# A change to a kernel

A Trainium2 kernel in raw Bass. Each change is traced through the code before it is run; then its result is given, and at the end why.

## The inputs

From the reference program:

~~~python
kernel_name = 'mk_flamingo_gated_d1_seqx_r8_e623b3'
~~~

The reference program's inputs, by name, type and shape:

~~~text
x: float32 [64, 128, 128]
ctx_1024: float32 [64, 120, 128]
g_xattn: float32 [1]
g_ffn: float32 [1]
L0_xattn_W_out: float32 [128, 128]
L0_xattn_b_out: float32 [128]
L0_ffn_ln_w: float32 [128]
L0_ffn_ln_b: float32 [128]
L0_ffn_router_w: float32 [128, 8]
L0_ffn_gate_w: float32 [8, 128, 256]
L0_ffn_up_w: float32 [8, 128, 256]
L0_ffn_down_w: float32 [8, 256, 128]
L0_ffn_sh_gate: float32 [128, 256]
L0_ffn_sh_up: float32 [128, 256]
L0_ffn_sh_down: float32 [256, 128]
~~~

## The kernel

This version passes the check below. Parts that the changes do not touch are left out, as marked.

~~~python
from contextlib import ExitStack
import concourse.bass as bass
from concourse import mybir
ALU = mybir.AluOpType
ACT = mybir.ActivationFunctionType
F32 = mybir.dt.float32
BF16 = mybir.dt.bfloat16
I32 = mybir.dt.int32
AX_X = mybir.AxisListType.X
P = 128
EPS = 1e-5
GROUP = 4
RING = 4
def flamingo_kernel(nc, x, ctx_in, g_xattn, g_ffn, w_out, b_out, ln_w, ln_b, router_w,
                    gate_w, up_w, down_w, sh_gate, sh_up, sh_down, out):
    B, S, H = x.shape
    K = ctx_in.shape[1]
    E, _, I = gate_w.shape
    assert S == P and H == P and B % (GROUP * RING) == 0 and I == 2 * P
    GROUPS = B // GROUP
    PAIRS = GROUPS // 2
    PT = 2 * GROUP
    TOKENS = B * S
    CHUNKS = I // P
    REGION = TOKENS + P
    TILES = TOKENS // P + E
    assert TILES % RING == 0
    Z_SCALE, MEAN, VAR, SCORE, TOKEN = H, H + 1, H + 2, H + 3, H + 4
    ROW = H + 5
    NO_TOKEN = 1 << 20
    CONSTS = 10
    scratch = nc.dram_tensor("sorted_rows", [E * REGION + P, ROW], F32).ap()
    out_rows = out.rearrange("b s h -> (b s) h")
    x_v = x.rearrange("b s h -> s b h")
    ctx_v = ctx_in.rearrange("b k h -> k b h")
    with ExitStack() as stack:
        def sb(name, shape, dt=F32):
            return stack.enter_context(nc.sbuf_tensor(name, shape, dt))
        def sem(name):
            return stack.enter_context(nc.semaphore(name))
        banks = [stack.enter_context(nc.psum_tensor(f"bank{i}", [P, 512], F32)) for i in range(8)]
        ident = sb("ident", [P, P])
        ones = sb("ones", [P, P], BF16)
        before = sb("before", [P, P], BF16)
        expert_rev = sb("expert_rev", [P, E])
        half_powers = sb("half_powers", [P, 3, GROUP])
        gates = sb("gates", [P, 2])
        tanh_g = sb("tanh_g", [P, 2])
        w_out_sb = sb("w_out_sb", [P, H])
# ... lines 50 to 59 left out
        x_sb = sb("x_sb", [P, RING, GROUP, H])
        ctx_sb = sb("ctx_sb", [P, RING, GROUP, H])
        x_st = sb("x_st", [P, GROUP, 6])
        x_mv = sb("x_mv", [P, GROUP, 2])
        x_ve = sb("x_ve", [P, GROUP])
        x_rs = sb("x_rs", [P, 2, GROUP])
        n1 = sb("n1", [P, 2, GROUP, H])
        n1T = sb("n1T", [P, GROUP * P])
        ctxT = sb("ctxT", [P, GROUP * K])
# ... lines 69 to 71 left out
        row_inv = sb("row_inv", [P, GROUP])
        probsT = sb("probsT", [P, GROUP * P])
        vals = sb("vals", [P, 2, GROUP * H])
        x1 = sb("x1", [P, GROUP, H])
        z_st = sb("z_st", [P, GROUP, 6])
        z_pw_in = sb("z_pw_in", [P, 3, GROUP])
        z_pw = sb("z_pw", [P, 2, 3, GROUP])
        z_t = sb("z_t", [P, GROUP])
        rows = sb("rows", [P, RING * GROUP, ROW])
        rows_i = rows[:, :, :].bitcast(I32)
# ... lines 82 to 124 left out
        s_const = sem("s_const")
        s_const0 = sem("s_const0")
        s_small = sem("s_small")
        s_big = sem("s_big")
        s_tanh = sem("s_tanh")
        s_woT = sem("s_woT")
        s_wo = sem("s_wo")
        s_down = sem("s_down")
        x_in = [sem(f"x_in{i}") for i in range(RING)]
        c_in = [sem(f"c_in{i}") for i in range(RING)]
        s_xst, s_xmv, s_xve, s_xrs = sem("s_xst"), sem("s_xmv"), sem("s_xve"), sem("s_xrs")
        s_n1 = sem("s_n1")
        s_n1T_ps, s_ctxT_ps, s_n1T, s_ctxT = sem("s_n1T_ps"), sem("s_ctxT_ps"), sem("s_n1T"), sem("s_ctxT")
        s_sc, s_val_ps, s_val = sem("s_sc"), sem("s_val_ps"), sem("s_val")
        s_max, s_prob = sem("s_max"), sem("s_prob")
        s_pT_ps, s_pT, s_att = sem("s_pT_ps"), sem("s_pT"), sem("s_att")
        s_inv, s_x1, s_zst, s_zmv = sem("s_inv"), sem("s_x1"), sem("s_zst"), sem("s_zmv")
        s_zin, s_zpw, s_zt, s_zsc = sem("s_zin"), sem("s_zpw"), sem("s_zt"), sem("s_zsc")
        s_z, s_zT_ps, s_xfT, s_lg = sem("s_z"), sem("s_zT_ps"), sem("s_xfT"), sem("s_lg")
        s_lg_sb, s_lmax, s_hit, s_rev, s_best = sem("s_lg_sb"), sem("s_lmax"), sem("s_hit"), sem("s_rev"), sem("s_best")
        s_hot, s_rank, s_place, s_phit = sem("s_hot"), sem("s_rank"), sem("s_place"), sem("s_phit")
        s_free, s_posf, s_pos = sem("s_free"), sem("s_posf"), sem("s_pos")
        s_elg, s_elg1, s_score, s_token = sem("s_elg"), sem("s_elg1"), sem("s_score"), sem("s_token")
        sent = [sem(f"sent{i}") for i in range(RING)]
# ... lines 149 to 158 left out
        b_n1T, b_ctxT, b_sc, b_val, b_pT, b_att, b_zT, b_lg = banks
# ... lines 160 to 163 left out
        def after(u, c, least):
            return not isinstance(u, int) or RING * u + c >= least
        def run_steps(eng, step, last, first_looped, end_looped):
            for t in range(first_looped):
                step(0, t)
            with eng.Fori(first_looped // RING, end_looped // RING) as u:
                for c in range(RING):
                    step(u, c)
            for t in range(end_looped, last + 1):
                step(0, t)
        def live(u, c, count):
            return not isinstance(u, int) or 0 <= RING * u + c < count
        block = stack.enter_context(nc.Block())
        @block.sync
        def _(sp):
# ... lines 179 to 213 left out
            def load_tile(u, c):
# ... lines 215 to 219 left out
                at = sp.value_load(tile_row[0:1, bass.ds(k, 1)], min_val=0, max_val=E * REGION)
                sp.dma_start(srow[:, slot], scratch[bass.ds(at, P), :]).then_inc(r_in[slot], 16)
            for c in range(RING):
                load_tile(0, c)
# ... lines 224 to 227 left out
        def _(pool):
            pool.memset(ident[:, :], 0.0).then_inc(s_const0, 1)
            pool.memset(before[:, :], 1.0).then_inc(s_const0, 1)
            pool.memset(ones[:, :], 1.0).then_inc(s_const, 1)
            pool.memset(half_powers[:, :, :], -0.5).then_inc(s_const0, 1)
            pool.memset(onehot[:, :, :], 0.0).then_inc(s_const, 1)
            pool.memset(filling[:, :], 0.0).then_inc(s_const0, 1)
            pool.wait_ge(s_const0, 4)
            pool.affine_select(out=ident[:, :], in_=ident[:, :], compare_op=ALU.not_equal, fill=1.0,
                               base=0, pattern=[[-1, P]], channel_multiplier=1).then_inc(s_const, 1)
            pool.affine_select(out=before[:, :], in_=before[:, :], compare_op=ALU.is_gt, fill=0.0,
                               base=0, pattern=[[1, P]], channel_multiplier=-1).then_inc(s_const, 1)
            pool.memset(half_powers[:, 1, :], 0.5).then_inc(s_const, 1)
            pool.memset(filling_i[:, TOKEN:TOKEN + 1], NO_TOKEN).then_inc(s_const, 1)
            pool.iota(expert_rev[:, :], pattern=[[-1, E]], base=E, channel_multiplier=0,
                      allow_small_or_imprecise_dtypes=True).then_inc(s_const, 1)
            pool.iota(first_free[:, :], pattern=[[REGION, E]], base=0, channel_multiplier=0,
                      allow_small_or_imprecise_dtypes=True).then_inc(s_free, 1)
            pool.iota(region_at[:, :], pattern=[[REGION, E]], base=0, channel_multiplier=0,
                      allow_small_or_imprecise_dtypes=True).then_inc(s_const, 1)
            pool.iota(steps128[:, :], pattern=[[P, TOKENS // P]], base=0, channel_multiplier=0,
                      allow_small_or_imprecise_dtypes=True).then_inc(s_const, 1)
            pool.iota(tile_no[:, :], pattern=[[1, TILES]], base=0, channel_multiplier=0,
                      allow_small_or_imprecise_dtypes=True).then_inc(s_const, 1)
            pool.iota(rows_i[:, :, TOKEN:TOKEN + 1], pattern=[[P, RING * GROUP], [0, 1]], base=0,
                      channel_multiplier=1).then_inc(s_token, RING)
            pool.wait_ge(s_const, CONSTS)
            spare_reg = pool.alloc_register("spare_pool")
            pool.reg_mov(spare_reg, 0)
            def wait_reg(sem, count):
                if not isinstance(count, int):
                    count = pool.to_reg(count)
                    pool.wait_ge(s_const, CONSTS)
                pool.wait_ge(sem, count)
            def x_scale(u, c):
                g = RING * u + c
                wait_reg(s_xmv, g + 1)
                pool.tensor_scalar(x_ve[:, :], x_mv[:, :, 1], EPS, float(H), ALU.add, ALU.mult).then_inc(s_xve, 1)
                wait_reg(s_xve, g + 1)
                pool.tensor_tensor(x_rs[:, c % 2, :], x_ve[:, :], half_powers[:, 0, :], ALU.pow).then_inc(s_xrs, 1)
            def z_scale(u, c):
                g, slot = RING * u + c, c % RING
                wait_reg(s_zmv, g + 1)
                var = rows[:, GROUP * slot:GROUP * slot + GROUP, VAR]
                pool.tensor_scalar(z_pw_in[:, 0, :], var, 1.0 + EPS, EPS * EPS, ALU.mult, ALU.add).then_inc(s_zin, 1)
                pool.tensor_scalar(z_pw_in[:, 1, :], var, 1.0 + EPS, EPS * EPS, ALU.mult, ALU.add).then_inc(s_zin, 1)
                pool.tensor_scalar(z_pw_in[:, 2, :], var, EPS, None, ALU.add).then_inc(s_zin, 1)
                wait_reg(s_zin, 3 * (g + 1))
                pool.tensor_tensor(z_pw[:, c % 2], z_pw_in[:, :, :], half_powers[:, :, :], ALU.pow).then_inc(s_zpw, 1)
            def z_back(u, c):
                g, slot = RING * u + c, c % RING
                wait_reg(s_zpw, g + 1)
                pool.tensor_scalar(z_t[:, :], z_pw[:, c % 2, 2, :], tanh_g[:, 1:2], 1.0, ALU.mult, ALU.add).then_inc(s_zt, 1)
                wait_reg(s_zt, g + 1)
                pool.tensor_tensor(rows[:, GROUP * slot:GROUP * slot + GROUP, Z_SCALE], z_t[:, :],
                                   z_pw[:, c % 2, 1, :], ALU.mult).then_inc(s_zsc, 1)
            def scatter(u, c):
                g, slot = RING * u + c, c % RING
                p = 2 * u + c // 2
                wait_reg(s_pos, p + 1)
                wait_reg(s_score, p + 1)
                wait_reg(s_zsc, g + 1)
                wait_reg(s_token, g + 1)
                for j in range(GROUP):
                    pool.indirect_dma_start(
                        out=scratch, out_offset=bass.IndirectOffsetOnAxis(
                            ap=pos[:, (c // 2) % 2, (c % 2) * GROUP + j:(c % 2) * GROUP + j + 1], axis=0),
                        in_=rows[:, GROUP * slot + j, :], in_offset=None).then_inc(sent[slot], 16)
            def next_tokens(u, c):
                g, slot = RING * u + c, c % RING
                wait_reg(sent[slot], 16 * GROUP * (u + c // RING + 1))
                mine = rows_i[:, GROUP * slot:GROUP * slot + GROUP, TOKEN]
                pool.tensor_scalar(mine, mine, RING * GROUP * P, None, ALU.add).then_inc(s_token, 1)
            pool.wait_ge(s_tanh, 1)
            def step(u, c):
                if live(u, c - 2, GROUPS):
                    z_scale(u, c - 2)
                if live(u, c, GROUPS):
                    x_scale(u, c)
                if live(u, c - 2, GROUPS):
                    z_back(u, c - 2)
                if live(u, c - 6, GROUPS) and live(u, c - 2, GROUPS):
                    next_tokens(u, c - 6)
                if live(u, c - 5, GROUPS):
                    scatter(u, c - 5)
            for t in range(8):
                step(0, t)
            with pool.Fori(2, GROUPS // RING) as u:
                for c in range(RING):
                    step(u, c)
            for t in range(GROUPS, GROUPS + 5):
                step(0, t)
            def base_of(u, c):
                k, slot = RING * u + c, c % RING
                wait_reg(r_in[slot], 16 * (u + c // RING + 1))
                if after(u, c, RING):
                    wait_reg(s_res, k - RING + 1)
                    wait_reg(stored[slot], 16 * (u + c // RING))
                pool.tensor_copy(token[:, slot:slot + 1], srow_i[:, slot, TOKEN:TOKEN + 1]).then_inc(s_tok2, 1)
                pool.tensor_scalar(base[:, slot, :], srow[:, slot, 0:H], srow[:, slot, Z_SCALE:Z_SCALE + 1],
                                   srow[:, slot, MEAN:MEAN + 1], ALU.mult, ALU.add).then_inc(s_base, 1)
            def store(u, c):
                k, slot = RING * u + c, c % RING
# ... lines 331 to 336 left out
            def step2(u, c):
                if live(u, c, TILES):
                    base_of(u, c)
                if live(u, c - 2, TILES):
                    store(u, c - 2)
# ... lines 342 to 345 left out
        def _(act):
# ... lines 347 to 352 left out
            def copy_transposed(u, c):
                g = RING * u + c
                act.wait_ge(s_n1T_ps, g + 1)
                if after(u, c, 1):
                    act.wait_ge(s_sc, g)
                act.activation(n1T[:, :], b_n1T[:, :], ACT.Copy).then_inc(s_n1T, 1)
                act.wait_ge(s_ctxT_ps, g + 1)
                if after(u, c, 1):
                    act.wait_ge(s_val_ps, g)
                act.activation(ctxT[:, :], b_ctxT[:, 0:GROUP * K], ACT.Copy).then_inc(s_ctxT, 1)
            def affine(u, c):
                g = RING * u + c
                act.wait_ge(s_zT_ps, g + 1)
                if after(u, c, 1):
                    act.wait_ge(s_lg, g)
                act.activation(xfT[:, :], b_zT[:, :], ACT.Identity, bias=lnb[:, :], scale=lnw[:, :]).then_inc(s_xfT, 1)
            def copy_probs(u, c):
                g = RING * u + c
                act.wait_ge(s_pT_ps, g + 1)
                if after(u, c, 1):
                    act.wait_ge(s_att, g)
                act.activation(probsT[0:K, :], b_pT[0:K, :], ACT.Copy).then_inc(s_pT, 1)
            def softmax_exp(u, c):
                g = RING * u + c
                act.wait_ge(s_max, g + 1)
                if after(u, c, 1):
                    act.wait_ge(s_pT_ps, g)
                if after(u, c, 2):
                    act.wait_ge(s_inv, g - 1)
                for j in range(GROUP):
                    last = act.activation(probs[:, j, :], b_sc[:, j * K:(j + 1) * K], ACT.Exp,
                                          bias=neg_max[:, c % 2, j:j + 1],
                                          accum_out=row_sum[:, c % 2, j:j + 1])
                last.then_inc(s_prob, 1)
            def score_exp(u, c):
                p = 2 * u + c // 2
                act.wait_ge(s_lmax, p + 1)
                act.activation(exp_lg[:, :], lg_max[:, :], ACT.Exp, scale=-1.0).then_inc(s_elg, 1)
            def step(u, c):
                if live(u, c, GROUPS):
                    copy_transposed(u, c)
                if live(u, c - 2, GROUPS):
                    affine(u, c - 2)
                if live(u, c - 1, GROUPS):
                    copy_probs(u, c - 1)
                if live(u, c, GROUPS):
                    softmax_exp(u, c)
                if c % 2 == 0 and live(u, c - 4, GROUPS):
                    score_exp(u, c - 4)
            run_steps(act, step, GROUPS + 2, RING, GROUPS)
            act.wait_ge(s_big, 16 * 6)
            act.activation(down[:, :, :, :], down_raw[:, :, :, :], ACT.Copy, scale=tanh_g[:, 1:2]).then_inc(s_down, 1)
            def affine2(u, c):
                k = RING * u + c
                act.wait_ge(s_zT2_ps, k + 1)
                if after(u, c, 2):
                    act.wait_ge(s_gus, k - 1)
                act.activation(xfT2[:, c % 2], b_zT2[:, 0:P], ACT.Identity, bias=lnb[:, :],
                               scale=lnw[:, :]).then_inc(s_xfT2, 1)
            def silus(u, c):
                k, slot = RING * u + c, c % RING
                act.wait_ge(s_gur, k + 1)
                if after(u, c, 2):
                    act.wait_ge(s_hr, k - 1)
                act.activation(act_r[:, c % 2], b_gur[c % 2][:, 0:I], ACT.Silu,
                               scale=srow[:, slot, SCORE:SCORE + 1]).then_inc(s_ar, 1)
                act.wait_ge(s_gus, k + 1)
                if after(u, c, 2):
                    act.wait_ge(s_hs, k - 1)
                act.activation(act_s[:, c % 2], b_gus[c % 2][:, 0:I], ACT.Silu).then_inc(s_as, 1)
            def step2(u, c):
                if live(u, c, TILES):
                    affine2(u, c)
                if live(u, c - 1, TILES):
                    silus(u, c - 1)
            run_steps(act, step2, TILES, RING, TILES)
        @block.vector
        def _(dve):
            spare_reg = dve.alloc_register("spare_dve")
            dve.reg_mov(spare_reg, 0)
            def wait_reg(sem, count):
                if not isinstance(count, int):
                    count = dve.to_reg(count)
                    dve.wait_ge(s_const, CONSTS)
                dve.wait_ge(sem, count)
            def x_stats(u, c):
                g, slot = RING * u + c, c % RING
                dve.wait_ge(x_in[slot], 16 * (u + c // RING + 1))
                for j in range(GROUP):
                    last = dve.bn_stats(x_st[:, j, :], x_sb[:, slot, j, :])
                last.then_inc(s_xst, 1)
                wait_reg(s_xst, g + 1)
                for j in range(GROUP):
                    last = dve.bn_aggr(x_mv[:, j, :], x_st[:, j, :])
                last.then_inc(s_xmv, 1)
            def x_norm(u, c):
                g, slot = RING * u + c, c % RING
                dve.wait_ge(s_xrs, g + 1)
                if after(u, c, 2):
                    dve.wait_ge(s_n1T_ps, g - 1)
                for j in range(GROUP):
                    last = dve.tensor_scalar(n1[:, c % 2, j, :], x_sb[:, slot, j, :], x_mv[:, j, 0:1],
                                             x_rs[:, c % 2, j:j + 1], ALU.subtract, ALU.mult)
                last.then_inc(s_n1, 1)
            def score_max(u, c):
                g = RING * u + c
                dve.wait_ge(s_sc, g + 1)
                if after(u, c, 2):
                    dve.wait_ge(s_prob, g - 1)
                dve.tensor_reduce(neg_max[:, c % 2], b_sc[:, 0:GROUP * K].rearrange("p (j k) -> p j k", k=K),
                                  AX_X, ALU.max, negate=True).then_inc(s_max, 1)
            def value_bias(u, c):
                g = RING * u + c
                dve.wait_ge(s_val_ps, g + 1)
                if after(u, c, 2):
                    dve.wait_ge(s_att, g - 1)
                bias = bias_b[0:K, :].rearrange("p (a h) -> p a h", a=1).to_broadcast([K, GROUP, H])
                dve.tensor_tensor(vals[0:K, c % 2].rearrange("p (j h) -> p j h", h=H),
                                  b_val[0:K, :].rearrange("p (j h) -> p j h", h=H), bias, ALU.add).then_inc(s_val, 1)
            def residual(u, c):
                g, slot = RING * u + c, c % RING
                dve.wait_ge(s_prob, g + 1)
                dve.reciprocal(row_inv[:, :], row_sum[:, c % 2]).then_inc(s_inv, 1)
                dve.wait_ge(s_inv, g + 1)
                dve.wait_ge(s_att, g + 1)
                for j in range(GROUP):
                    last = dve.scalar_tensor_tensor(x1[:, j, :], b_att[:, j * H:(j + 1) * H], row_inv[:, j:j + 1],
                                                    x_sb[:, slot, j, :], ALU.mult, ALU.add)
                last.then_inc(s_x1, 1)
                dve.wait_ge(s_x1, g + 1)
                for j in range(GROUP):
                    last = dve.bn_stats(z_st[:, j, :], x1[:, j, :])
                last.then_inc(s_zst, 1)
                wait_reg(s_zst, g + 1)
                if after(u, c, RING):
                    wait_reg(sent[slot], 16 * GROUP * (u + c // RING))
                for j in range(GROUP):
                    last = dve.bn_aggr(rows[:, GROUP * slot + j, MEAN:VAR + 1], z_st[:, j, :])
                last.then_inc(s_zmv, 1)
            def z_norm(u, c):
                g, slot = RING * u + c, c % RING
                dve.wait_ge(s_zpw, g + 1)
                dve.wait_ge(s_zmv, g + 1)
                for j in range(GROUP):
                    at = GROUP * slot + j
                    last = dve.tensor_scalar(rows[:, at, 0:H], x1[:, j, :], rows[:, at, MEAN:MEAN + 1],
                                             z_pw[:, c % 2, 0, j:j + 1], ALU.subtract, ALU.mult)
                last.then_inc(s_z, 1)
            rev = expert_rev[:, :].rearrange("p (a e) -> p a e", a=1).to_broadcast([P, PT, E])
            def over_experts(v):
                return v.rearrange("p (t a) -> p t a", a=1).to_broadcast([P, PT, E])
            def choose(u, c):
                p = 2 * u + c // 2
                dve.wait_ge(s_lg, 2 * p + 2)
# ... lines 507 to 521 left out
            def positions(u, c):
# ... lines 523 to 533 left out
                dve.wait_ge(s_phit, p + 1)
                dve.tensor_reduce(pos_f[:, :], place_hit[:, :, :], AX_X, ALU.add).then_inc(s_posf, 1)
                dve.wait_ge(s_elg1, p + 1)
                half = PT * ((c // 2) % 2)
                dve.reciprocal(rows[:, half:half + PT, SCORE], exp_lg1[:, :]).then_inc(s_score, 1)
                dve.wait_ge(s_posf, p + 1)
                if after(u, c, RING):
                    for s in (c % RING, (c + 1) % RING):
                        dve.wait_ge(sent[s], 16 * GROUP * (u + c // RING))
                dve.tensor_copy(pos[:, (c // 2) % 2, :], pos_f[:, :]).then_inc(s_pos, 1)
            dve.wait_ge(s_const, CONSTS)
            dve.wait_ge(s_wo, 2)
            def step(u, c):
                routed = c % 2 == 1 and live(u, c - 5, GROUPS)
                if routed:
                    choose(u, c - 5)
                if live(u, c - 1, GROUPS):
                    score_max(u, c - 1)
                    value_bias(u, c - 1)
                if live(u, c - 2, GROUPS):
                    residual(u, c - 2)
                if live(u, c, GROUPS):
                    x_stats(u, c)
                if routed:
                    positions(u, c - 5)
                if live(u, c - 2, GROUPS):
                    z_norm(u, c - 2)
                if live(u, c, GROUPS):
                    x_norm(u, c)
            for t in range(8):
                step(0, t)
            with dve.Fori(2, GROUPS // RING) as u:
                for c in range(RING):
                    step(u, c)
            for t in range(GROUPS, GROUPS + 4):
                step(0, t)
            made = [0]
            def link(ins):
                made[0] += 1
                ins.then_inc(s_tab, 1)
                dve.wait_ge(s_tab, made[0])
            NT = TOKENS // P
# ... lines 576 to 597 left out
            def hiddenT(u, c):
                k = RING * u + c
                dve.wait_ge(s_hT_ps, k + 1)
                if after(u, c, 2):
                    dve.wait_ge(s_dn, k - 1)
                dve.tensor_copy(hidT_r[:, c % 2], b_hT[:, 0:I]).then_inc(s_hT, 1)
            def hidden(u, c):
# ... lines 605 to 611 left out
                if after(u, c, 2):
                    dve.wait_ge(s_dn, k - 1)
                dve.tensor_tensor(hid_s[:, c % 2], b_gus[c % 2][:, I:2 * I], act_s[:, c % 2], ALU.mult).then_inc(s_hs, 1)
            def result(u, c):
                k, slot = RING * u + c, c % RING
                dve.wait_ge(s_dn, k + 1)
                dve.wait_ge(s_base, k + 1)
                if after(u, c, RING):
                    dve.wait_ge(stored[slot], 16 * (u + c // RING))
                dve.tensor_tensor(res[:, slot, :], b_dn[c % 2][:, 0:H], base[:, slot, :], ALU.add).then_inc(s_res, 1)
            def step2(u, c):
                if live(u, c - 1, TILES):
                    hidden(u, c - 1)
                if live(u, c - 2, TILES):
                    hiddenT(u, c - 2)
                    result(u, c - 2)
            run_steps(dve, step2, TILES + 1, 2 * RING, TILES)
        @block.tensor
        def _(pe):
            pe.wait_ge(s_const, CONSTS)
            pe.wait_ge(s_small, 16 * 7)
            pe.transpose(b_sc[:, 0:H], w_out_sb[:, :], ident[:, :]).then_inc(s_woT, 1)
            pe.wait_ge(s_wo, 2)
            def transposes(u, c):
                g, slot = RING * u + c, c % RING
# ... lines 637 to 648 left out
            def z_transposes(u, c):
                g, slot = RING * u + c, c % RING
                pe.wait_ge(s_z, g + 1)
                if after(u, c, 1):
                    pe.wait_ge(s_xfT, g)
                for j in range(GROUP):
                    last = pe.transpose(b_zT[:, j * P:(j + 1) * P], rows[:, GROUP * slot + j, 0:H], ident[:, :])
                last.then_inc(s_zT_ps, 1)
# ... lines 657 to 672 left out
            def logits(u, c):
                g = RING * u + c
                p = 2 * u + c // 2
                pe.wait_ge(s_xfT, g + 1)
                if after(u, c, 2):
                    if c % 2 == 0:
                        pe.wait_ge(s_lg_sb, p)
                    else:
                        pe.wait_ge(s_free, p + 1)
                for j in range(GROUP):
                    last = pe.matmul(lg_ps[:, (c % 2) * GROUP + j, :], xfT[:, j * P:(j + 1) * P], router[:, :],
                                     start=True, stop=True)
                last.then_inc(s_lg, 1)
            def probs_transposes(u, c):
                g = RING * u + c
                pe.wait_ge(s_prob, g + 1)
                if after(u, c, 1):
                    pe.wait_ge(s_pT, g)
                for j in range(GROUP):
                    last = pe.transpose(b_pT[0:K, j * P:(j + 1) * P], probs[:, j, :], ident[:, :])
                last.then_inc(s_pT_ps, 1)
            def attend(u, c):
                g = RING * u + c
                pe.wait_ge(s_pT, g + 1)
                pe.wait_ge(s_val, g + 1)
                if after(u, c, 1):
                    pe.wait_ge(s_x1, g)
                for j in range(GROUP):
                    last = pe.matmul(b_att[:, j * H:(j + 1) * H], probsT[0:K, j * P:(j + 1) * P],
                                     vals[0:K, c % 2, j * H:(j + 1) * H], start=True, stop=True)
                last.then_inc(s_att, 1)
            def ranks(u, c):
                p = 2 * u + c // 2
                pe.wait_ge(s_hot, p + 1)
                pe.wait_ge(s_free, p + 1)
                pe.matmul(rank_ps, before[:, :], onehot[:, :, :], start=True, stop=False)
                for t in range(PT):
                    later = PT - t
                    last = pe.matmul(rank_ps[:, t + 1:PT + 1, :], ones[:, :],
                                     onehot[:, t:t + 1, :].to_broadcast([P, later, E]),
                                     start=False, stop=(t == PT - 1))
                last.then_inc(s_rank, 1)
            def step(u, c):
                if live(u, c, GROUPS):
                    transposes(u, c)
                if live(u, c - 2, GROUPS):
                    z_transposes(u, c - 2)
                if live(u, c, GROUPS):
                    scores(u, c)
                if live(u, c - 2, GROUPS):
                    logits(u, c - 2)
                if live(u, c - 1, GROUPS):
                    probs_transposes(u, c - 1)
                    attend(u, c - 1)
                if c % 2 == 0 and live(u, c - 4, GROUPS):
                    ranks(u, c - 4)
            run_steps(pe, step, GROUPS + 2, RING, GROUPS)
            pe.wait_ge(s_table, 1)
            pe.wait_ge(s_big, 16 * 6)
            pe.wait_ge(s_down, 1)
# ... lines 733 to 754 left out
            def hidden_transposes(u, c):
                k = RING * u + c
                pe.wait_ge(s_hr, k + 1)
                if after(u, c, 1):
                    pe.wait_ge(s_hT, k)
                for n in range(CHUNKS):
                    last = pe.transpose(b_hT[:, n * P:(n + 1) * P], hid_r[:, c % 2, n * P:(n + 1) * P], ident[:, :])
                last.then_inc(s_hT_ps, 1)
# ... lines 763 to 775 left out
                                     start=False, stop=(n == CHUNKS - 1))
                last.then_inc(s_dn, 1)
            def step2(u, c):
                if live(u, c, TILES):
                    z_transpose(u, c)
                if live(u, c - 1, TILES):
                    gate_and_up(u, c - 1)
                if live(u, c - 2, TILES):
                    hidden_transposes(u, c - 2)
                    down_products(u, c - 2)
            run_steps(pe, step2, TILES + 1, RING, TILES)
_INS = ["x", "ctx_1024", "g_xattn", "g_ffn", "L0_xattn_W_out", "L0_xattn_b_out", "L0_ffn_ln_w", "L0_ffn_ln_b",
        "L0_ffn_router_w", "L0_ffn_gate_w", "L0_ffn_up_w", "L0_ffn_down_w", "L0_ffn_sh_gate", "L0_ffn_sh_up",
        "L0_ffn_sh_down"]
def kernel(**inputs):
# ... lines 791 to 796 left out
    for name in _INS:
        a = np.ascontiguousarray(inputs[name])
        arrays[f"in_{name}"] = a
        args.append(nc.dram_tensor(f"in_{name}", a.shape, mb.dt.from_np(a.dtype), kind="ExternalInput").ap())
    shape = tuple(inputs["x"].shape)
    args.append(nc.dram_tensor("out_0", shape, mb.dt.float32, kind="ExternalOutput").ap())
# ... lines 803 to 806 left out
~~~

## The check

Each version is built for the chip and then run in the instruction-level simulator with its race detector on. The run must end, and the outputs must be finite and agree with the reference within bounds. A version can fail by a data race, a semaphore race, a deadlock, NaN or inf, wrong values, a read of memory that it has not written, or a refusal by the build. The simulator fills memory that was never written with NaN and refuses most reads of bytes that still belong to an earlier tile.

## Change 1, to the kernel above

~~~diff
--- before.py
+++ after.py
@@ -25,10 +25,10 @@
     REGION = TOKENS + P
     TILES = TOKENS // P + E
     assert TILES % RING == 0
-    Z_SCALE, MEAN, VAR, SCORE, TOKEN = H, H + 1, H + 2, H + 3, H + 4
-    ROW = H + 5
+    Z_SCALE, MEAN, SCORE, TOKEN = H, H + 1, H + 2, H + 3
+    ROW = H + 4
     NO_TOKEN = 1 << 20
-    CONSTS = 10
+    CONSTS = 9
     scratch = nc.dram_tensor("sorted_rows", [E * REGION + P, ROW], F32).ap()
     out_rows = out.rearrange("b s h -> (b s) h")
     x_v = x.rearrange("b s h -> s b h")
@@ -43,7 +43,6 @@
         ones = sb("ones", [P, P], BF16)
         before = sb("before", [P, P], BF16)
         expert_rev = sb("expert_rev", [P, E])
-        half_powers = sb("half_powers", [P, 3, GROUP])
         gates = sb("gates", [P, 2])
         tanh_g = sb("tanh_g", [P, 2])
         w_out_sb = sb("w_out_sb", [P, H])
@@ -60,9 +59,16 @@
         x_sb = sb("x_sb", [P, RING, GROUP, H])
         ctx_sb = sb("ctx_sb", [P, RING, GROUP, H])
         x_st = sb("x_st", [P, GROUP, 6])
-        x_mv = sb("x_mv", [P, GROUP, 2])
-        x_ve = sb("x_ve", [P, GROUP])
-        x_rs = sb("x_rs", [P, 2, GROUP])
+        x_mv = sb("x_mv", [P, 2, GROUP, 2])
+        z_mv = sb("z_mv", [P, 2, GROUP, 2])
+        sq = sb("sq", [P, 2, 3, GROUP])
+        ln_sq = sb("ln_sq", [P, 3, GROUP])
+        root0 = sb("root0", [P, 3, GROUP])
+        root0_2 = sb("root0_2", [P, 3, GROUP])
+        root_err = sb("root_err", [P, 3, GROUP])
+        root = sb("root", [P, 2, 3, GROUP])
+        z_bias = sb("z_bias", [P, 2, GROUP])
+        z_len = sb("z_len", [P, GROUP])
         n1 = sb("n1", [P, 2, GROUP, H])
         n1T = sb("n1T", [P, GROUP * P])
         ctxT = sb("ctxT", [P, GROUP * K])
@@ -72,10 +78,8 @@
         row_inv = sb("row_inv", [P, GROUP])
         probsT = sb("probsT", [P, GROUP * P])
         vals = sb("vals", [P, 2, GROUP * H])
-        x1 = sb("x1", [P, GROUP, H])
+        x1 = sb("x1", [P, 2, GROUP, H])
         z_st = sb("z_st", [P, GROUP, 6])
-        z_pw_in = sb("z_pw_in", [P, 3, GROUP])
-        z_pw = sb("z_pw", [P, 2, 3, GROUP])
         z_t = sb("z_t", [P, GROUP])
         rows = sb("rows", [P, RING * GROUP, ROW])
         rows_i = rows[:, :, :].bitcast(I32)
@@ -132,14 +136,15 @@
         s_down = sem("s_down")
         x_in = [sem(f"x_in{i}") for i in range(RING)]
         c_in = [sem(f"c_in{i}") for i in range(RING)]
-        s_xst, s_xmv, s_xve, s_xrs = sem("s_xst"), sem("s_xmv"), sem("s_xve"), sem("s_xrs")
+        s_xst, s_xmv, s_xsq = sem("s_xst"), sem("s_xmv"), sem("s_xsq")
+        s_lnsq, s_root0, s_root02, s_rerr, s_root = sem("s_lnsq"), sem("s_root0"), sem("s_root02"), sem("s_rerr"), sem("s_root")
         s_n1 = sem("s_n1")
         s_n1T_ps, s_ctxT_ps, s_n1T, s_ctxT = sem("s_n1T_ps"), sem("s_ctxT_ps"), sem("s_n1T"), sem("s_ctxT")
         s_sc, s_val_ps, s_val = sem("s_sc"), sem("s_val_ps"), sem("s_val")
         s_max, s_prob = sem("s_max"), sem("s_prob")
         s_pT_ps, s_pT, s_att = sem("s_pT_ps"), sem("s_pT"), sem("s_att")
         s_inv, s_x1, s_zst, s_zmv = sem("s_inv"), sem("s_x1"), sem("s_zst"), sem("s_zmv")
-        s_zin, s_zpw, s_zt, s_zsc = sem("s_zin"), sem("s_zpw"), sem("s_zt"), sem("s_zsc")
+        s_zsq, s_zb, s_zlen, s_zt, s_zsc = sem("s_zsq"), sem("s_zb"), sem("s_zlen"), sem("s_zt"), sem("s_zsc")
         s_z, s_zT_ps, s_xfT, s_lg = sem("s_z"), sem("s_zT_ps"), sem("s_xfT"), sem("s_lg")
         s_lg_sb, s_lmax, s_hit, s_rev, s_best = sem("s_lg_sb"), sem("s_lmax"), sem("s_hit"), sem("s_rev"), sem("s_best")
         s_hot, s_rank, s_place, s_phit = sem("s_hot"), sem("s_rank"), sem("s_place"), sem("s_phit")
@@ -229,15 +234,13 @@
             pool.memset(ident[:, :], 0.0).then_inc(s_const0, 1)
             pool.memset(before[:, :], 1.0).then_inc(s_const0, 1)
             pool.memset(ones[:, :], 1.0).then_inc(s_const, 1)
-            pool.memset(half_powers[:, :, :], -0.5).then_inc(s_const0, 1)
             pool.memset(onehot[:, :, :], 0.0).then_inc(s_const, 1)
             pool.memset(filling[:, :], 0.0).then_inc(s_const0, 1)
-            pool.wait_ge(s_const0, 4)
+            pool.wait_ge(s_const0, 3)
             pool.affine_select(out=ident[:, :], in_=ident[:, :], compare_op=ALU.not_equal, fill=1.0,
                                base=0, pattern=[[-1, P]], channel_multiplier=1).then_inc(s_const, 1)
             pool.affine_select(out=before[:, :], in_=before[:, :], compare_op=ALU.is_gt, fill=0.0,
                                base=0, pattern=[[1, P]], channel_multiplier=-1).then_inc(s_const, 1)
-            pool.memset(half_powers[:, 1, :], 0.5).then_inc(s_const, 1)
             pool.memset(filling_i[:, TOKEN:TOKEN + 1], NO_TOKEN).then_inc(s_const, 1)
             pool.iota(expert_rev[:, :], pattern=[[-1, E]], base=E, channel_multiplier=0,
                       allow_small_or_imprecise_dtypes=True).then_inc(s_const, 1)
@@ -259,34 +262,22 @@
                     count = pool.to_reg(count)
                     pool.wait_ge(s_const, CONSTS)
                 pool.wait_ge(sem, count)
-            def x_scale(u, c):
-                g = RING * u + c
-                wait_reg(s_xmv, g + 1)
-                pool.tensor_scalar(x_ve[:, :], x_mv[:, :, 1], EPS, float(H), ALU.add, ALU.mult).then_inc(s_xve, 1)
-                wait_reg(s_xve, g + 1)
-                pool.tensor_tensor(x_rs[:, c % 2, :], x_ve[:, :], half_powers[:, 0, :], ALU.pow).then_inc(s_xrs, 1)
-            def z_scale(u, c):
+            def x_norm(u, c):
                 g, slot = RING * u + c, c % RING
-                wait_reg(s_zmv, g + 1)
-                var = rows[:, GROUP * slot:GROUP * slot + GROUP, VAR]
-                pool.tensor_scalar(z_pw_in[:, 0, :], var, 1.0 + EPS, EPS * EPS, ALU.mult, ALU.add).then_inc(s_zin, 1)
-                pool.tensor_scalar(z_pw_in[:, 1, :], var, 1.0 + EPS, EPS * EPS, ALU.mult, ALU.add).then_inc(s_zin, 1)
-                pool.tensor_scalar(z_pw_in[:, 2, :], var, EPS, None, ALU.add).then_inc(s_zin, 1)
-                wait_reg(s_zin, 3 * (g + 1))
-                pool.tensor_tensor(z_pw[:, c % 2], z_pw_in[:, :, :], half_powers[:, :, :], ALU.pow).then_inc(s_zpw, 1)
-            def z_back(u, c):
-                g, slot = RING * u + c, c % RING
-                wait_reg(s_zpw, g + 1)
-                pool.tensor_scalar(z_t[:, :], z_pw[:, c % 2, 2, :], tanh_g[:, 1:2], 1.0, ALU.mult, ALU.add).then_inc(s_zt, 1)
-                wait_reg(s_zt, g + 1)
-                pool.tensor_tensor(rows[:, GROUP * slot:GROUP * slot + GROUP, Z_SCALE], z_t[:, :],
-                                   z_pw[:, c % 2, 1, :], ALU.mult).then_inc(s_zsc, 1)
+                wait_reg(s_root, g + 1)
+                if after(u, c, 2):
+                    wait_reg(s_n1T_ps, g - 1)
+                for j in range(GROUP):
+                    last = pool.tensor_scalar(n1[:, c % 2, j, :], x_sb[:, slot, j, :], x_mv[:, c % 2, j, 0:1],
+                                              root[:, c % 2, 0, j:j + 1], ALU.subtract, ALU.mult)
+                last.then_inc(s_n1, 1)
             def scatter(u, c):
                 g, slot = RING * u + c, c % RING
                 p = 2 * u + c // 2
                 wait_reg(s_pos, p + 1)
                 wait_reg(s_score, p + 1)
                 wait_reg(s_zsc, g + 1)
+                wait_reg(s_z, g + 1)
                 wait_reg(s_token, g + 1)
                 for j in range(GROUP):
                     pool.indirect_dma_start(
@@ -298,25 +289,14 @@
                 wait_reg(sent[slot], 16 * GROUP * (u + c // RING + 1))
                 mine = rows_i[:, GROUP * slot:GROUP * slot + GROUP, TOKEN]
                 pool.tensor_scalar(mine, mine, RING * GROUP * P, None, ALU.add).then_inc(s_token, 1)
-            pool.wait_ge(s_tanh, 1)
             def step(u, c):
-                if live(u, c - 2, GROUPS):
-                    z_scale(u, c - 2)
+                if live(u, c - 6, GROUPS):
+                    scatter(u, c - 6)
                 if live(u, c, GROUPS):
-                    x_scale(u, c)
-                if live(u, c - 2, GROUPS):
-                    z_back(u, c - 2)
-                if live(u, c - 6, GROUPS) and live(u, c - 2, GROUPS):
-                    next_tokens(u, c - 6)
-                if live(u, c - 5, GROUPS):
-                    scatter(u, c - 5)
-            for t in range(8):
-                step(0, t)
-            with pool.Fori(2, GROUPS // RING) as u:
-                for c in range(RING):
-                    step(u, c)
-            for t in range(GROUPS, GROUPS + 5):
-                step(0, t)
+                    x_norm(u, c)
+                if live(u, c - 8, GROUPS - RING):
+                    next_tokens(u, c - 8)
+            run_steps(pool, step, GROUPS + 5, 2 * RING, GROUPS)
             def base_of(u, c):
                 k, slot = RING * u + c, c % RING
                 wait_reg(r_in[slot], 16 * (u + c // RING + 1))
@@ -388,18 +368,37 @@
                 p = 2 * u + c // 2
                 act.wait_ge(s_lmax, p + 1)
                 act.activation(exp_lg[:, :], lg_max[:, :], ACT.Exp, scale=-1.0).then_inc(s_elg, 1)
+            def first_roots(u, c, lo, hi):
+                act.wait_ge(s_xsq if hi == 1 else s_zsq, RING * u + c + 1 if hi == 1 else RING * u + c - 2)
+                act.activation(ln_sq[:, lo:hi, :], sq[:, c % 2, lo:hi, :], ACT.Ln).then_inc(s_lnsq, 1)
+                act.wait_ge(s_lnsq, RING * u + c + 1)
+                act.activation(root0[:, lo:hi, :], ln_sq[:, lo:hi, :], ACT.Exp, scale=-0.5).then_inc(s_root0, 1)
+            def z_norm(u, c):
+                g, slot = RING * u + c, c % RING
+                act.wait_ge(s_zb, g + 1)
+                if after(u, c, RING):
+                    act.wait_ge(sent[slot], 16 * GROUP * (u + c // RING))
+                for j in range(GROUP):
+                    last = act.activation(rows[:, GROUP * slot + j, 0:H], x1[:, c % 2, j, :], ACT.Identity,
+                                          bias=z_bias[:, c % 2, j:j + 1], scale=root[:, (c + 1) % 2, 1, j:j + 1])
+                last.then_inc(s_z, 1)
             def step(u, c):
-                if live(u, c, GROUPS):
-                    copy_transposed(u, c)
+                if live(u, c - 1, GROUPS):
+                    copy_transposed(u, c - 1)
+                if live(u, c - 4, GROUPS):
+                    affine(u, c - 4)
                 if live(u, c - 2, GROUPS):
-                    affine(u, c - 2)
+                    copy_probs(u, c - 2)
+                lo, hi = (0 if live(u, c, GROUPS) else 1), (3 if live(u, c - 3, GROUPS) else 1)
+                if lo < hi:
+                    first_roots(u, c, lo, hi)
                 if live(u, c - 1, GROUPS):
-                    copy_probs(u, c - 1)
-                if live(u, c, GROUPS):
-                    softmax_exp(u, c)
-                if c % 2 == 0 and live(u, c - 4, GROUPS):
-                    score_exp(u, c - 4)
-            run_steps(act, step, GROUPS + 2, RING, GROUPS)
+                    softmax_exp(u, c - 1)
+                if live(u, c - 3, GROUPS):
+                    z_norm(u, c - 3)
+                if c % 2 == 0 and live(u, c - 6, GROUPS):
+                    score_exp(u, c - 6)
+            run_steps(act, step, GROUPS + 4, 2 * RING, GROUPS)
             act.wait_ge(s_big, 16 * 6)
             act.activation(down[:, :, :, :], down_raw[:, :, :, :], ACT.Copy, scale=tanh_g[:, 1:2]).then_inc(s_down, 1)
             def affine2(u, c):
@@ -421,10 +420,10 @@
                     act.wait_ge(s_hs, k - 1)
                 act.activation(act_s[:, c % 2], b_gus[c % 2][:, 0:I], ACT.Silu).then_inc(s_as, 1)
             def step2(u, c):
+                if live(u, c - 1, TILES):
+                    silus(u, c - 1)
                 if live(u, c, TILES):
                     affine2(u, c)
-                if live(u, c - 1, TILES):
-                    silus(u, c - 1)
             run_steps(act, step2, TILES, RING, TILES)
         @block.vector
         def _(dve):
@@ -438,22 +437,15 @@
             def x_stats(u, c):
                 g, slot = RING * u + c, c % RING
                 dve.wait_ge(x_in[slot], 16 * (u + c // RING + 1))
+                if after(u, c, 2):
+                    dve.wait_ge(s_n1, g - 1)
                 for j in range(GROUP):
                     last = dve.bn_stats(x_st[:, j, :], x_sb[:, slot, j, :])
                 last.then_inc(s_xst, 1)
                 wait_reg(s_xst, g + 1)
                 for j in range(GROUP):
-                    last = dve.bn_aggr(x_mv[:, j, :], x_st[:, j, :])
+                    last = dve.bn_aggr(x_mv[:, c % 2, j, :], x_st[:, j, :])
                 last.then_inc(s_xmv, 1)
-            def x_norm(u, c):
-                g, slot = RING * u + c, c % RING
-                dve.wait_ge(s_xrs, g + 1)
-                if after(u, c, 2):
-                    dve.wait_ge(s_n1T_ps, g - 1)
-                for j in range(GROUP):
-                    last = dve.tensor_scalar(n1[:, c % 2, j, :], x_sb[:, slot, j, :], x_mv[:, j, 0:1],
-                                             x_rs[:, c % 2, j:j + 1], ALU.subtract, ALU.mult)
-                last.then_inc(s_n1, 1)
             def score_max(u, c):
                 g = RING * u + c
                 dve.wait_ge(s_sc, g + 1)
@@ -464,6 +456,7 @@
             def value_bias(u, c):
                 g = RING * u + c
                 dve.wait_ge(s_val_ps, g + 1)
+                dve.wait_ge(s_wo, 2)
                 if after(u, c, 2):
                     dve.wait_ge(s_att, g - 1)
                 bias = bias_b[0:K, :].rearrange("p (a h) -> p a h", a=1).to_broadcast([K, GROUP, H])
@@ -475,29 +468,59 @@
                 dve.reciprocal(row_inv[:, :], row_sum[:, c % 2]).then_inc(s_inv, 1)
                 dve.wait_ge(s_inv, g + 1)
                 dve.wait_ge(s_att, g + 1)
-                for j in range(GROUP):
-                    last = dve.scalar_tensor_tensor(x1[:, j, :], b_att[:, j * H:(j + 1) * H], row_inv[:, j:j + 1],
-                                                    x_sb[:, slot, j, :], ALU.mult, ALU.add)
+                if after(u, c, 2):
+                    dve.wait_ge(s_z, g - 1)
+                for j in range(GROUP):
+                    last = dve.scalar_tensor_tensor(x1[:, c % 2, j, :], b_att[:, j * H:(j + 1) * H],
+                                                    row_inv[:, j:j + 1], x_sb[:, slot, j, :], ALU.mult, ALU.add)
                 last.then_inc(s_x1, 1)
                 dve.wait_ge(s_x1, g + 1)
                 for j in range(GROUP):
-                    last = dve.bn_stats(z_st[:, j, :], x1[:, j, :])
+                    last = dve.bn_stats(z_st[:, j, :], x1[:, c % 2, j, :])
                 last.then_inc(s_zst, 1)
                 wait_reg(s_zst, g + 1)
+                for j in range(GROUP):
+                    last = dve.bn_aggr(z_mv[:, c % 2, j, :], z_st[:, j, :])
+                last.then_inc(s_zmv, 1)
+            def squares(u, c, lo, hi):
+                g = RING * u + c
+                if lo == 0:
+                    dve.wait_ge(s_xmv, g + 1)
+                    dve.tensor_scalar(sq[:, c % 2, 0, :], x_mv[:, c % 2, :, 1], EPS, float(H),
+                                      ALU.add, ALU.mult).then_inc(s_xsq, 1)
+                if hi == 3:
+                    dve.wait_ge(s_zmv, g - 2)
+                    var = z_mv[:, (c + 1) % 2, :, 1]
+                    dve.tensor_scalar(sq[:, c % 2, 1, :], var, 1.0 + EPS, EPS * EPS, ALU.mult, ALU.add)
+                    dve.tensor_scalar(sq[:, c % 2, 2, :], var, EPS, None, ALU.add).then_inc(s_zsq, 1)
+            def roots(u, c, lo, hi):
+                t, h = RING * u + c, c % 2
+                dve.wait_ge(s_root0, t + 1)
+                y = root0[:, lo:hi, :]
+                dve.tensor_tensor(root0_2[:, lo:hi, :], y, y, ALU.mult).then_inc(s_root02, 1)
+                dve.wait_ge(s_root02, t + 1)
+                if after(u, c, 3):
+                    dve.wait_ge(s_rerr, t)
+                dve.scalar_tensor_tensor(root_err[:, lo:hi, :], root0_2[:, lo:hi, :], -0.5, sq[:, h, lo:hi, :],
+                                         ALU.mult, ALU.mult).then_inc(s_rerr, 1)
+                dve.wait_ge(s_rerr, t + 1)
+                if after(u, c, 5):
+                    dve.wait_ge(s_z, t - 4)
+                dve.scalar_tensor_tensor(root[:, h, lo:hi, :], root_err[:, lo:hi, :], 1.5, y,
+                                         ALU.add, ALU.mult).then_inc(s_root, 1)
+            def z_scalars(u, c):
+                g, slot, h = RING * u + c, c % RING, (c + 1) % 2
+                mine = rows[:, GROUP * slot:GROUP * slot + GROUP, :]
+                dve.wait_ge(s_root, g + 4)
+                dve.scalar_tensor_tensor(z_bias[:, c % 2], z_mv[:, c % 2, :, 0], -1.0, root[:, h, 1, :],
+                                         ALU.mult, ALU.mult).then_inc(s_zb, 1)
+                dve.tensor_tensor(z_len[:, :], sq[:, h, 1, :], root[:, h, 1, :], ALU.mult).then_inc(s_zlen, 1)
+                dve.tensor_scalar(z_t[:, :], root[:, h, 2, :], tanh_g[:, 1:2], 1.0, ALU.mult, ALU.add).then_inc(s_zt, 1)
                 if after(u, c, RING):
-                    wait_reg(sent[slot], 16 * GROUP * (u + c // RING))
-                for j in range(GROUP):
-                    last = dve.bn_aggr(rows[:, GROUP * slot + j, MEAN:VAR + 1], z_st[:, j, :])
-                last.then_inc(s_zmv, 1)
-            def z_norm(u, c):
-                g, slot = RING * u + c, c % RING
-                dve.wait_ge(s_zpw, g + 1)
-                dve.wait_ge(s_zmv, g + 1)
-                for j in range(GROUP):
-                    at = GROUP * slot + j
-                    last = dve.tensor_scalar(rows[:, at, 0:H], x1[:, j, :], rows[:, at, MEAN:MEAN + 1],
-                                             z_pw[:, c % 2, 0, j:j + 1], ALU.subtract, ALU.mult)
-                last.then_inc(s_z, 1)
+                    dve.wait_ge(sent[slot], 16 * GROUP * (u + c // RING))
+                dve.tensor_copy(mine[:, :, MEAN], z_mv[:, c % 2, :, 0])
+                dve.wait_ge(s_zt, g + 1)
+                dve.tensor_tensor(mine[:, :, Z_SCALE], z_t[:, :], z_len[:, :], ALU.mult).then_inc(s_zsc, 1)
             rev = expert_rev[:, :].rearrange("p (a e) -> p a e", a=1).to_broadcast([P, PT, E])
             def over_experts(v):
                 return v.rearrange("p (t a) -> p t a", a=1).to_broadcast([P, PT, E])
@@ -542,31 +565,27 @@
                         dve.wait_ge(sent[s], 16 * GROUP * (u + c // RING))
                 dve.tensor_copy(pos[:, (c // 2) % 2, :], pos_f[:, :]).then_inc(s_pos, 1)
             dve.wait_ge(s_const, CONSTS)
-            dve.wait_ge(s_wo, 2)
             def step(u, c):
-                routed = c % 2 == 1 and live(u, c - 5, GROUPS)
+                routed = c % 2 == 0 and live(u, c - 6, GROUPS)
                 if routed:
-                    choose(u, c - 5)
+                    choose(u, c - 6)
+                if live(u, c - 3, GROUPS):
+                    residual(u, c - 3)
+                if routed:
+                    positions(u, c - 6)
+                if live(u, c, GROUPS):
+                    x_stats(u, c)
+                lo, hi = (0 if live(u, c, GROUPS) else 1), (3 if live(u, c - 3, GROUPS) else 1)
+                if lo < hi:
+                    squares(u, c, lo, hi)
                 if live(u, c - 1, GROUPS):
                     score_max(u, c - 1)
                     value_bias(u, c - 1)
-                if live(u, c - 2, GROUPS):
-                    residual(u, c - 2)
-                if live(u, c, GROUPS):
-                    x_stats(u, c)
-                if routed:
-                    positions(u, c - 5)
-                if live(u, c - 2, GROUPS):
-                    z_norm(u, c - 2)
-                if live(u, c, GROUPS):
-                    x_norm(u, c)
-            for t in range(8):
-                step(0, t)
-            with dve.Fori(2, GROUPS // RING) as u:
-                for c in range(RING):
-                    step(u, c)
-            for t in range(GROUPS, GROUPS + 4):
-                step(0, t)
+                if lo < hi:
+                    roots(u, c, lo, hi)
+                if live(u, c - 3, GROUPS):
+                    z_scalars(u, c - 3)
+            run_steps(dve, step, GROUPS + 4, 2 * RING, GROUPS)
             made = [0]
             def link(ins):
                 made[0] += 1
@@ -620,10 +639,11 @@
                     dve.wait_ge(stored[slot], 16 * (u + c // RING))
                 dve.tensor_tensor(res[:, slot, :], b_dn[c % 2][:, 0:H], base[:, slot, :], ALU.add).then_inc(s_res, 1)
             def step2(u, c):
+                if live(u, c - 2, TILES):
+                    hiddenT(u, c - 2)
                 if live(u, c - 1, TILES):
                     hidden(u, c - 1)
                 if live(u, c - 2, TILES):
-                    hiddenT(u, c - 2)
                     result(u, c - 2)
             run_steps(dve, step2, TILES + 1, 2 * RING, TILES)
         @block.tensor
@@ -713,20 +733,20 @@
                                      start=False, stop=(t == PT - 1))
                 last.then_inc(s_rank, 1)
             def step(u, c):
-                if live(u, c, GROUPS):
-                    transposes(u, c)
+                if live(u, c - 1, GROUPS):
+                    transposes(u, c - 1)
+                if live(u, c - 4, GROUPS):
+                    z_transposes(u, c - 4)
+                if live(u, c - 1, GROUPS):
+                    scores(u, c - 1)
+                if live(u, c - 4, GROUPS):
+                    logits(u, c - 4)
+                if c % 2 == 0 and live(u, c - 6, GROUPS):
+                    ranks(u, c - 6)
                 if live(u, c - 2, GROUPS):
-                    z_transposes(u, c - 2)
-                if live(u, c, GROUPS):
-                    scores(u, c)
-                if live(u, c - 2, GROUPS):
-                    logits(u, c - 2)
-                if live(u, c - 1, GROUPS):
-                    probs_transposes(u, c - 1)
-                    attend(u, c - 1)
-                if c % 2 == 0 and live(u, c - 4, GROUPS):
-                    ranks(u, c - 4)
-            run_steps(pe, step, GROUPS + 2, RING, GROUPS)
+                    probs_transposes(u, c - 2)
+                    attend(u, c - 2)
+            run_steps(pe, step, GROUPS + 4, 2 * RING, GROUPS)
             pe.wait_ge(s_table, 1)
             pe.wait_ge(s_big, 16 * 6)
             pe.wait_ge(s_down, 1)
@@ -776,12 +796,13 @@
                                      start=False, stop=(n == CHUNKS - 1))
                 last.then_inc(s_dn, 1)
             def step2(u, c):
+                if live(u, c - 2, TILES):
+                    hidden_transposes(u, c - 2)
+                if live(u, c - 1, TILES):
+                    gate_and_up(u, c - 1)
                 if live(u, c, TILES):
                     z_transpose(u, c)
-                if live(u, c - 1, TILES):
-                    gate_and_up(u, c - 1)
                 if live(u, c - 2, TILES):
-                    hidden_transposes(u, c - 2)
                     down_products(u, c - 2)
             run_steps(pe, step2, TILES + 1, RING, TILES)
 _INS = ["x", "ctx_1024", "g_xattn", "g_ffn", "L0_xattn_W_out", "L0_xattn_b_out", "L0_ffn_ln_w", "L0_ffn_ln_b",
~~~

### Trace

1. The diff, hunk by hunk.
- Constants: `VAR` goes, `ROW = H + 4`, `CONSTS` 10 → 9.
- `half_powers` removed.
- `x_mv` gains a parity axis; new `z_mv`, `sq`, `ln_sq`, `root0`, `root0_2`, `root_err`, `root`, `z_bias`, `z_len`.
- `x1` gains a parity axis; `z_pw_in`, `z_pw` removed.
- Semaphores: new `s_xsq`, `s_lnsq`, `s_root0`, `s_root02`, `s_rerr`, `s_root`, `s_zsq`, `s_zb`, `s_zlen`.
- Pool setup: two memsets go, `s_const0` wait 4 → 3.
- Pool: `x_scale`, `z_scale`, `z_back` go; `x_norm` moves here; `scatter` gains `s_z`.
- Pool step: `wait_ge(s_tanh, 1)` removed; lags changed.
- ACT: new `first_roots`, `z_norm`; lags changed; `step2` reordered.
- DVE: `x_stats` waits on `s_n1`; `value_bias` waits on `s_wo`; `residual` writes `x1`, `z_mv` by parity; new `squares`, `roots`, `z_scalars`; step relagged; `step2` reordered.
- PE: `step` relagged, `step2` reordered.

2. Counts. `s_const` is raised by `ones`, `onehot`, two `affine_select`, `filling_i`, `expert_rev`, `region_at`, `steps128`, `tile_no`: 9, matching `CONSTS`. `s_const0` is raised by `ident`, `before`, `filling`: 3. Both agree.

3. Steps 0 to 2 (`lo, hi = 0, 1`). DVE step 0: `x_stats(0)`, `squares` raises `s_xsq` to 1. ACT step 0: `first_roots` waits `s_xsq >= 1`, raises `s_lnsq`, then `s_root0`. DVE `roots` waits `s_root0 >= 1` and raises `s_root` to 1. Pool `x_norm(0)` waits `s_root >= 1`; that chain also covers its read of `x_mv`. PE step 1 transposes group 0, ACT copies, PE scores, DVE step 1 `score_max(0)`, ACT `softmax_exp(0)`. PE step 2 attends group 0, DVE step 3 `residual(0)` follows. Every wait is met so far.

4. From step 3 (`hi == 3`), ACT waits `s_zsq >= t - 2`: at t = 3 that is 1, raised by the last instruction of `squares`. The writes of `sq[..., 0]` and `sq[..., 1]` come earlier on DVE and rely on that one increment, the same last-of-group pattern as `last.then_inc`. The `root` parity: step t writes `root[:, t % 2, 1:3]` for group t − 3, and `z_scalars(g)` reads `h = (c + 1) % 2` = (g + 3) % 2. `s_root >= g + 4` is the count after step g + 3. Indices match. In the tail `s_lnsq` and `s_root0` rise once per step through GROUPS + 2, as the waits `t + 1` require.

5. `z_len`, a new name. Writer: `dve.tensor_tensor(z_len[:, :], sq[:, h, 1, :], root[:, h, 1, :], ALU.mult).then_inc(s_zlen, 1)`. Reader: `dve.tensor_tensor(mine[:, :, Z_SCALE], z_t[:, :], z_len[:, :], ALU.mult)`. Is the read ordered after the write? No printed line waits on `s_zlen`. The only wait in between is `dve.wait_ge(s_zt, g + 1)`, raised by the `z_t` instruction that is issued after the `z_len` one. The Trainium skill, VectorE: DVE Perf Modes, states that a same-engine read after write needs a semaphore or an intervening op. Here the wait is on a later DVE instruction's completion, the relation that every `last.then_inc` group relies on. This is a weak point, not a proven race.

6. `tanh_g` on DVE. The old reader was Pool's `z_back`, behind `pool.wait_ge(s_tanh, 1)`. That wait is deleted, and the read moves to `dve.tensor_scalar(z_t[:, :], root[:, h, 2, :], tanh_g[:, 1:2], ...)`. DVE has no printed wait on `s_tanh`. The writer is in left-out lines (ACT's prologue, 347 to 352, is unseen). If it sits there, DVE's waits on `s_root0`, raised by later ACT instructions, order it. The printed lines neither close nor prove this.

7. Deadlock around routing, pair 0, step 6. DVE: `choose(0)` waits `s_lg >= 2`, from PE step 5 `logits(1)`. Then `residual(3)` needs `s_att >= 4` (PE step 5) and `s_z >= 2` (ACT step 4). Then `positions(0)` needs the ranks and `s_elg1`, downstream of ACT's `score_exp`. `score_exp(0)` is now the last call of ACT step 6, behind `first_roots(6)`, `softmax_exp(5)` and `z_norm(3)`.

8. `first_roots` at t = 6 waits `s_zsq >= 4`. `squares` raises `s_zsq` at t = 3, 4, 5, 6, so the value 4 comes from DVE step 6's `squares`. In DVE's step, `squares` is issued after `positions(u, c - 6)`. `positions` contains `dve.wait_ge(s_elg1, p + 1)` before `dve.reciprocal(..., exp_lg1[:, :])`. `exp_lg` is written only by `score_exp`, which raises `s_elg`.

9. Who raises `s_elg1`? Not a printed Pool, ACT or PE line. Its increment lies in the left-out parts of `choose` or `positions`, and the diff does not touch them. No printed line waits on `s_elg` or writes `exp_lg1`. In the old schedule, DVE step 5 ran `choose(0)` and `positions(0)`, while ACT ran `score_exp(0)` at the end of its step 4, waiting on `s_lmax >= 1`. It needed only DVE work up to `choose(0)`, so a DVE wait on `s_elg` in step 5 could be met. The `SCORE` value of pair p is 1/`exp_lg1`, which must derive from `exp_lg` of the same pair. So DVE must wait on `s_elg >= p + 1` at or before that `s_elg1` wait, inside the same step; the exact line is left out.

10. The cycle at t = 6. DVE stops in `positions(0)` (or `choose(0)`) until `s_elg >= 1`. ACT reaches `score_exp(0)` only after `first_roots(6)`, which needs `s_zsq >= 4`; `s_zsq` stands at 3 until DVE passes `positions`. `softmax_exp(5)` likewise needs `s_max >= 6` from `score_max(5)`, and `z_norm(3)` needs `s_zb >= 4`, both later in DVE step 6. No other engine raises these semaphores. Both engines block on every schedule.

11. PE at step 6, briefly. `logits(2)` waits `s_lg_sb >= 1` from the routing code, then `ranks(0)` waits `s_hot >= 1` and `s_free >= 1`. `scores(5)` needs ACT's `copy_transposed(5)`, which precedes the block. `z_transposes(2)` needs `s_z >= 3` from ACT step 5. PE adds no earlier stop.

12. Buffer reuse before step 6. `sq[:, h]` is rewritten at t + 2 after DVE's wait on `s_root0 >= t + 1`, which follows the `Ln` read. `root0` is rewritten at t + 1 after `s_xsq` or `s_zsq` of step t + 1, raised after `roots(t)` was issued. `root[:, h, 0]` is read by Pool `x_norm(t − 2)`; `x_stats(t)` waits `s_n1 >= t − 1` first. `root[:, h, 1]` is guarded by `s_z >= t − 4`, `z_bias` by `residual`'s `s_z >= g − 1`. Same-engine rewrites of `root0_2`, `ln_sq`, `z_len` follow waits on later instructions. Pool's new operands are all SBUF, which is legal. The `step2` reorderings are never reached.

13. Weighing. The DVE–ACT cycle at step 6 holds on every schedule once the run gets there. A race report on `z_len` or `tanh_g` at step 3 would come earlier, but each is only possible and appears covered by later-instruction waits. The forecast is a deadlock, with a data race second.

Verdict before the run: it deadlocks (chance of passing: 4 in 100).

### Result

The version deadlocked.

~~~text
DeadlockException: Deadlock detected!
simulate(): machine quiescent with 12 timeline(s) still parked — deadlock:
  Core 0: DVE waits for ACT, ACT waits for DVE.
  The program has branches, so an instruction said to be still to come may never run.
  Core 0: DVE is stuck at I-1701 (TensorScalarPtr, kernel.py:556): s_elg (Sem162) is 0 and must be >= 1. ACT I-1083 (Activation, kernel.py:370) would add 1, but comes 12 instructions after I-1067, where ACT is stuck; 5 more instructions would add to it.
  Core 0: ACT is stuck at I-1067 (Activation, kernel.py:373): s_zsq (Sem141) is 3 and must be >= 4. DVE I-1723 (TensorScalarPtr, kernel.py:495) would add 1, but comes 15 instructions after I-1701, where DVE is stuck; 8 more instructions would add to it.
  Core 0: SP is stuck at I-3798 (FusedRegOps, just before kernel.py:188): s_x1 (Sem138) is 4 and must be >= 5. DVE I-1754 (TensorSca
~~~

## Trying a fix

Step 10 found this cycle: DVE's parked wait `s_elg >= 1` and ACT's parked wait `s_zsq >= 4`, still 3, are its two sides. SP's `s_x1 >= 5` follows; the message is cut there. ACT must issue `score_exp` before `first_roots`; that keeps DVE's order.

~~~diff
--- before.py
+++ after.py
@@ -390,4 +390,6 @@
                 if live(u, c - 2, GROUPS):
                     copy_probs(u, c - 2)
+                if c % 2 == 0 and live(u, c - 6, GROUPS):
+                    score_exp(u, c - 6)
                 lo, hi = (0 if live(u, c, GROUPS) else 1), (3 if live(u, c - 3, GROUPS) else 1)
                 if lo < hi:
@@ -397,6 +399,4 @@
                 if live(u, c - 3, GROUPS):
                     z_norm(u, c - 3)
-                if c % 2 == 0 and live(u, c - 6, GROUPS):
-                    score_exp(u, c - 6)
             run_steps(act, step, GROUPS + 4, 2 * RING, GROUPS)
             act.wait_ge(s_big, 16 * 6)
~~~

`score_exp` needs `s_lmax`, which DVE must raise before it parks on `s_elg`. The ACT calls now ahead of it need only earlier steps and PE work that asks DVE for no more than `choose`. Every count stays the same. The risk is a fault that the deadlock hid: an unordered read of `z_len` or `tanh_g`, the left-out table code, or the reordered `step2` functions. The printed waits of `step2` show no cycle, so a pass is likelier. Chance of passing: 77 in 100.

The patched version passed the check.

The run confirms that the move cures the cycle; the patched version was not run on a chip. It adds no wait, but `first_roots` now queues behind ACT's wait on `s_lmax`. "ACT must issue" is too strong: DVE could instead issue `positions` after `z_scalars`, untested. That the ACT calls ahead of `score_exp` need DVE for "no more than `choose`" rested partly on left-out lines, such as the one that raises `s_hot`.

## Why change 1 failed

The rule comes from the code: a wait holds everything behind it on its engine. Before the change, the calls up to `score_exp(0)` in ACT's step 4 needed from DVE's step 5 nothing later than `choose(0)` and `score_max(4)`, both issued before `positions(0)`. A chip would hang too (not run): the Trainium skill, Debugging Trainium Hangs, names unsatisfiable semaphore waits as a cause of hangs.

The trace in hindsight. Steps 8 and 10 decided it, and their counts hold. One sentence of step 9 is false: in the old schedule `score_exp(0)` needed more than DVE work up to `choose(0)`, because `softmax_exp(4)` stood before it and waited for `s_max` to reach 5, raised by `score_max(4)` after `choose(0)` in DVE's step 5. That call still precedes `positions(0)`, so the step's conclusion holds. Step 9 inferred the wait on `s_elg` from left-out lines; the message confirms it and places it inside `positions`, since line 556 is line 533 of the original. One sentence of step 5 is false too: the wait on `s_zt` is not the only one between the write and the read of `z_len`, since from group 4 on `z_scalars` also waits on `sent[slot]`; that wait counts scatters, not the `z_len` write, so the doubt stays as it was. Step 11 rested on the left-out `transposes` and `scores`, and step 6 on ACT's unseen prologue. The doubts of steps 5 and 6, `z_len` without a wait on `s_zlen` and `tanh_g` without a printed wait on `s_tanh`, stand unchanged in the patched version, so the detector does not report them; that settles nothing about the chip.

To carry over. When a change alters the lags or the order of calls inside each engine's step, go through the first steps, the steady state and the tail, and check for each cross-engine wait that its increment is not queued, directly or through other engines, behind a wait on something that the waiting engine issues later.
